# A change to a kernel

A Trainium2 kernel in raw Bass. Each change is traced through the code before it is run; then its result is given, and at the end why.

## The inputs

From the reference program:

~~~python
kernel_name = 'mk_flamingo_gated_d1_seqx_r4_4ac406'
~~~

The reference program's inputs, by name, type and shape:

~~~text
x: float32 [128, 128, 256]
ctx_1024: float32 [128, 128, 256]
fside_Bx16xSxS2_0: float32 [128, 16, 128, 128]
g_xattn: float32 [1]
g_ffn: float32 [1]
L0_xattn_Wq: float32 [256, 256]
L0_xattn_bq: float32 [256]
L0_xattn_Aq: float32 [8, 256]
L0_xattn_Bq: float32 [256, 8]
L0_xattn_Wk: float32 [256, 256]
L0_xattn_bk: float32 [256]
L0_xattn_Ak: float32 [8, 256]
L0_xattn_Bk: float32 [256, 8]
L0_xattn_Wv: float32 [256, 256]
L0_xattn_bv: float32 [256]
L0_xattn_Av: float32 [8, 256]
L0_xattn_Bv: float32 [256, 8]
L0_ffn_Wg: float32 [256, 8]
L0_ffn_bg: float32 [8]
L0_ffn_W1: float32 [8, 256, 256]
L0_ffn_b1: float32 [8, 256]
L0_ffn_W2: float32 [8, 256, 256]
L0_ffn_b2: float32 [8, 256]
~~~

## The kernel

This version passes the check below. Parts that the changes do not touch are left out, as marked.

~~~python
from contextlib import ExitStack
import concourse.bass as bass
from concourse import mybir
F32 = mybir.dt.float32
I32 = mybir.dt.int32
BF16 = mybir.dt.bfloat16
ALU = mybir.AluOpType
ACT = mybir.ActivationFunctionType
AX = mybir.AxisListType
P = 128
N = 128
HID = 256
KC = HID // P
HEADS = 16
D = HID // HEADS
RANK = 8
LORA = 16.0 / RANK
EXPERTS = 8
EPS = 1e-5
TOKENS = N * P
U = 8
FT = 256
HALVES = FT // P
TILES = 72
FU = 8
NO_TOKEN = 1 << 20
STRIDE = TOKENS + FT
DUMMY = EXPERTS * STRIDE
ROW = 272
KINDS = 2 * EXPERTS
TO_FT = float(3 << 30)
CELL = 32
STRIP = 32
STRIPS = P // STRIP
C_ID, C_TRI, C_ONE, C_RUN, C_BASE = 0, 128, 256, 384, 416
C_HALF = 448
C_ODD, C_EVEN = 449, 450
C_PART = 451
C_TAKE = 454
C_EB = 486
C_JUMP = 494
C_NEXT = 510
C_ROW = 526
C_ACC = 527
C_END = 567
class At:
    def __init__(self, i, k, width):
        self.i, self.k, self.width = i, k, width
    def slot(self, m):
        return self.k % m
    def n(self, mul=1, add=0):
        v = self.k * mul + add
        return self.i * (self.width * mul) + v
    def per(self, m, mul=1, add=0):
        v = (self.k // m) * mul + add
        return self.i * (self.width // m * mul) + v
    def minus(self, lag):
        return At(self.i, self.k - lag, self.width)
    def reached(self, least):
        return not isinstance(self.i, int) or self.i * self.width + self.k >= least
def run_steps(eng, first, last, width, loop_rounds, body, heads=None):
    a, b = loop_rounds
    for s in range(first, a * width):
        body(0, s)
    with eng.bass.Fori(a, b, engines=bass.OrderedEngineSet([eng.engine]), head_slot=heads) as i:
        for k in range(width):
            body(i, k)
    for s in range(b * width, last + 1):
        body(0, s)
def flamingo_block(nc, x, ctx_in, bias, g_xattn, g_ffn, wqT, bq, aq, bqT, wkT, bk, ak, bkT, wvT, bv, av, bvT,
                   wg, bg, w1, w2, b2, consts, ids_const, out):
    ctx = ExitStack()
    with ctx:
        def sb(name, shape, dt=F32):
            return ctx.enter_context(nc.sbuf_tensor(name, shape, dt))
        def sem(name):
            return ctx.enter_context(nc.semaphore(name))
        rows_dram = nc.dram_tensor("rows_dram", (DUMMY + FT, ROW), F32, kind="Internal").ap()
        b2_dram = nc.dram_tensor("b2_dram", (EXPERTS, 3, HID), BF16, kind="Internal").ap()
        cst = sb("cst", [P, C_END])
        ids8 = sb("ids8", [P, 8])
        vacant = sb("vacant", [P, 2 * ROW])
        ident, tri, ones = cst[:, C_ID:C_ID + P], cst[:, C_TRI:C_TRI + P], cst[:, C_ONE:C_ONE + P]
        minus_half = sb("minus_half", [P, 1])
        take = cst[:, C_TAKE:C_TAKE + 32]
        half_rows = [cst[:, C_EVEN:C_EVEN + 1], cst[:, C_ODD:C_ODD + 1]]
        run_on = cst[:, C_RUN:C_RUN + 32]
        add_on = cst[:, C_ACC:C_ACC + 40]
        ebase = cst[:, C_BASE:C_BASE + 32].rearrange("p (j e) -> p j e", e=EXPERTS)
        W = {w: sb(f"w{w}", [P, KC, HID]) for w in "qkv"}
        A = {w: sb(f"a{w}", [RANK, HID]) for w in "qkv"}
        B = {w: sb(f"b{w}", [RANK, HID]) for w in "qkv"}
        bq_col = sb("bq_col", [P, KC])
        bk_col = sb("bk_col", [P, KC])
        bk_half = sb("bk_half", [P, 2, KC])
        bv_3, bv_rest = sb("bv_3", [3, HID]), sb("bv_rest", [3, 2, HID])
        bv_parts = sb("bv_parts", [3, 3, HID], BF16)
        bv_sum = sb("bv_sum", [3, 2, HID], BF16)
        bv_rows = sb("bv_rows", [P, HID], BF16)
        top3 = sb("top3", [P, P], BF16)
        bg_all = sb("bg_all", [P, EXPERTS])
        wg_sb = sb("wg_sb", [P, KC, EXPERTS])
        g_raw = sb("g_raw", [P, 2])
        tg = sb("tg", [P, 2])
        x_sb = sb("x_sb", [P, 8, HID])
        ctx_sb = sb("ctx_sb", [P, 4, HID])
        sc = sb("sc", [P, 4, HEADS * P])
        xn = sb("xn", [P, 2, HID])
        XT = sb("XT", [P, 2, 2 * KC, 2 * P])
        QT = sb("QT", [P, 2, KC, 2 * P])
        KT = sb("KT", [P, 2, KC, 2, 2, P])
        V = sb("V", [P, 8, HEADS, CELL])
        PT = sb("PT", [P, 2, HEADS * P])
        OT = sb("OT", [P, HEADS // 4 * P])
# ... lines 115 to 121 left out
        LT = sb("LT", [P, P])
# ... lines 123 to 125 left out
        L = sb("L", [P, 4, EXPERTS])
# ... lines 127 to 129 left out
        SEEN = [tally[:, 1 - g, 4:44] for g in range(2)]
        SUMS = [tally[:, g, 0:40] for g in range(2)]
        OH = [z.rearrange("p (e j) -> p j e", j=5)[:, 1:5, :] for z in SEEN]
        CNT = [z.rearrange("p (e j) -> p j e", j=5) for z in SUMS]
# ... lines 134 to 160 left out
        bank = [ctx.enter_context(nc.psum_tensor(f"bank{i}", [P, 512], F32)) for i in range(8)]
        b_s, b_t = bank[0:4], bank[4:6]
        b_x, b_o = bank[6], bank[7]
        b_v, b_x2 = b_s[2], b_s[3]
# ... lines 165 to 169 left out
        s_cst, s_id, s_b, s_g, s_set, s_warm = (sem(t) for t in ("s_cst", "s_id", "s_b", "s_g", "s_set", "s_warm"))
        s_bv, s_b2, b2_out = sem("s_bv"), sem("s_b2"), sem("b2_out")
        vacant_ok, vacant_out, tail_out = sem("vacant_ok"), sem("vacant_out"), sem("tail_out")
        s_setp, s_setd, s_seta, s_setg = sem("s_setp"), sem("s_setd"), sem("s_seta"), sem("s_setg")
        s_set3, s_setb, s_setr, s_ones = sem("s_set3"), sem("s_setb"), sem("s_setr"), sem("s_ones")
        x_in = [sem(f"x_in{i}") for i in range(8)]
        ctx_inn = [sem(f"ctx_in{i}") for i in range(4)]
        bias_in = [sem(f"bias_in{i}") for i in range(4)]
        st_ok, mv_ok = [sem(f"st_ok{i}") for i in range(2)], [sem(f"mv_ok{i}") for i in range(2)]
        ve_ok, rs_ok, xn_ok, xn2_ok = (sem(t) for t in ("ve_ok", "rs_ok", "xn_ok", "xn2_ok"))
        shift_ok = [sem(f"shift_ok{i}") for i in range(2)]
        xt_ready, xt_evac = sem("xt_ready"), sem("xt_evac")
        v_ready, v_evac = sem("v_ready"), sem("v_evac")
        q_ready, q_evac, k_ready, k_evac = sem("q_ready"), sem("q_evac"), sem("k_ready"), sem("k_evac")
        s_ready, s_used, max_ok, sub_ok = sem("s_ready"), sem("s_used"), sem("max_ok"), sem("sub_ok")
        tr_ready, pt_ready = sem("tr_ready"), sem("pt_ready")
        o_ready, y_ok = sem("o_ready"), sem("y_ok")
        ot_ready, ot_evac = sem("ot_ready"), sem("ot_evac")
        rden_ok, x2_ok = sem("rden_ok"), sem("x2_ok")
        x2_out = [sem(f"x2_out{i}") for i in range(8)]
        x2t_ready, x2t_evac = sem("x2t_ready"), sem("x2t_evac")
        l_ok, lmax_ok, best_ok, run_ok, oh_ok, cnt_ok = (
            sem(t) for t in ("l_ok", "lmax_ok", "best_ok", "run_ok", "oh_ok", "cnt_ok"))
        id_ok = sem("id_ok")
        lt_ready, lt_evac, s_wg = sem("lt_ready"), sem("lt_evac"), sem("s_wg")
        pos_ok, where_ok, slotf_ok, slot_ok = (sem(t) for t in ("pos_ok", "where_ok", "slotf_ok", "slot_ok"))
        c_ready, s_tab, eb_ok, eb_ready, tab_ok = (
            sem(t) for t in ("c_ready", "s_tab", "eb_ok", "eb_ready", "tab_ok"))
        w1_in = [sem(f"w1_in{i}") for i in range(4)]
        w2_in = [sem(f"w2_in{i}") for i in range(4)]
        ids_ok, inv_ok, x2g_ok = sem("ids_ok"), sem("inv_ok"), sem("x2g_ok")
        xg_in = [sem(f"xg_in{i}") for i in range(8)]
        gt_ready, gt_evac, h_ready, h_ok, y_ready, og_ok = (
            sem(t) for t in ("gt_ready", "gt_evac", "h_ready", "h_ok", "y_ready", "og_ok"))
        og_out = [sem(f"og_out{i}") for i in range(2)]
        SETUP_DMAS = 4
        FIRST_DMAS = 2
        WARM = 12
        SETUP_V, SETUP_W = 2, 5
        BV_OPS = 7
        x_seq = x.rearrange("(a n) s h -> n s (a h)", a=1)
        ctx_seq = ctx_in.rearrange("(a n) s h -> n s (a h)", a=1)
        bias_seq = bias.rearrange("n h q k -> n q h k")
        out_rows = out.rearrange("n s h -> (n s) h")
        LOOP = (2, N // U - 1)
        FIRST, LAST = -6, N + 8
        FLOOP = (1, TILES // FU - 1)
        FFIRST, FLAST = -3, TILES + 1
        block = ctx.enter_context(nc.Block())
        def seq(i, k, lag):
            t = At(i, k - lag, U)
            if isinstance(i, int) and not 0 <= i * U + k - lag < N:
                return None
            return t
        def tile(i, k, lag):
            t = At(i, k - lag, FU)
            if isinstance(i, int) and not 0 <= i * FU + k - lag < TILES:
                return None
            return t
        def norms_at(i, k):
            which = [n for n, lag in enumerate((-5, 2)) if seq(i, k, lag)]
            return (which[0], which[-1] + 1) if which else None
        @block.sync
        def _(sp):
            def load(dst, src, done):
                sp.dma_start(dst, src).then_inc(done, 16)
            load(x_sb[:, 0, :], x_seq[0], x_in[0])
            load(cst[:, 0:P], consts[:, 0:P], s_id)
# ... lines 238 to 240 left out
            def step(i, k):
                t = seq(i, k, -6) if k > FIRST else None
                if t:
                    if t.reached(4):
                        sp.wait_ge(xt_ready, t.n(1, -3))
                        sp.nop(nofuse=True)
                    sp.dma_start(ctx_sb[:, t.slot(4), :], ctx_seq[t.n()]).then_inc(ctx_inn[t.slot(4)], 16)
                if t:
                    if t.reached(8):
                        sp.wait_ge(x2_ok, t.n(1, -7))
                        sp.nop(nofuse=True)
                        sp.wait_ge(xn_ok, t.n(1, -7))
                        sp.nop(nofuse=True)
                    sp.dma_start(x_sb[:, t.slot(8), :], x_seq[t.n()]).then_inc(x_in[t.slot(8)], 16)
                t = seq(i, k, -3)
                if t:
                    if t.reached(4):
                        sp.wait_ge(tr_ready, t.n(4, -12))
                        sp.nop(nofuse=True)
                    for h in range(0, HEADS, 8):
                        sp.dma_start(sc[:, t.slot(4), h * P:(h + 8) * P].rearrange("p (h k) -> p h k", h=8),
                                     bias_seq[t.n(), :, h:h + 8, :]).then_inc(bias_in[t.slot(4)], 16)
                if isinstance(i, int) and k == 2:
                    sp.wait_ge(vacant_ok, 3)
                    sp.dma_start(rows_dram[DUMMY:DUMMY + FT, :].rearrange("(p a) r -> p (a r)", p=P),
                                 vacant[:]).then_inc(vacant_out, 16)
                    sp.wait_ge(s_b2, 4)
                    sp.dma_start(b2_dram, b2_parts[:]).then_inc(b2_out, 16)
            step(0, FIRST + 1)
            load(cst[:, P:C_END], consts[:, P:C_END], s_cst)
            load(bv_3[:], bv.partition_broadcast(3), s_b)
            load(bq_col[:], bq, s_b)
            load(bk_col[:], bk, s_b)
            for k in range(FIRST + 2, -1):
                step(0, k)
            load(wg_sb[:], wg, s_set)
            load(bg_all[:], bg.partition_broadcast(P), s_set)
            load(ids8[:], ids_const, s_set)
            load(b2_all[:], b2, s_set)
            run_steps(sp, -1, LAST, U, LOOP, step)
            for q in x2_out:
                sp.wait_ge(q, 16 * (N // 8))
            sp.wait_ge(vacant_out, 16)
# ... lines 284 to 316 left out
        def _(pool):
            nc.gpsimd.memset(minus_half[:], -0.5).then_inc(s_setg, 1)
            nc.gpsimd.memset(x2n[:, :, HID:ROW], 0.0).then_inc(s_setg, 1)
            pool.wait_ge(s_setg, 2)
            def subtract_max(t, h):
                pool.wait_ge(max_ok, t.n(2, h + 1))
                s = sc[:, t.slot(4), 1024 * h:1024 * h + 1024].rearrange("p (h k) -> p h k", h=8)
                m = negmax[:, t.slot(2), 8 * h:8 * h + 8].unsqueeze(2).broadcast_to([P, 8, P])
                nc.gpsimd.tensor_tensor(s, s, m, ALU.add).then_inc(sub_ok, 1)
            def step(i, k):
                cur = seq(i, k, 0)
                if cur:
                    subtract_max(cur, 0)
                    subtract_max(cur, 1)
                norms = norms_at(i, k)
                if norms:
                    a, b = norms
                    here, row = At(i, k, U), (k - 2) % 8
                    ahead, done = seq(i, k, -5), seq(i, k, 2)
                    if done and done.reached(8):
                        pool.wait_ge(x2_out[row], done.per(8, 16))
                    if ahead:
                        pool.wait_ge(mv_ok[0], ahead.n(1, 1))
                    if done:
                        pool.wait_ge(mv_ok[1], done.n(1, 1))
                    pool.nop(nofuse=True)
                    nc.gpsimd.tensor_scalar(ve[:, a:b], mv[:, a:b, 1], EPS, None, ALU.add).then_inc(ve_ok, 1)
                    pool.wait_ge(ve_ok, here.n(1, 6))
                    nc.gpsimd.tensor_tensor(ln[:, row, a:b, 0], ve[:, a:b], minus_half.broadcast_to([P, b - a]),
                                            ALU.pow).then_inc(rs_ok, 1)
                    pool.wait_ge(rs_ok, here.n(1, 6))
                    pool.nop(nofuse=True)
                    for n in range(a, b):
                        nc.gpsimd.tensor_scalar(ln[:, row, n, 1:2], ln[:, row, n, 0:1], mv[:, n, 0:1], -1.0,
                                                ALU.mult, ALU.mult).then_inc(shift_ok[n], 1)
                t = seq(i, k, 9)
                if t:
                    pool.wait_ge(slot_ok, t.per(4, 1, 1))
                    pool.wait_ge(id_ok, t.per(4, 1, 1))
                    pool.wait_ge(xn2_ok, t.n(1, 1))
                    pool.nop(nofuse=True)
                    g, j = t.k // 4 % 2, t.slot(4)
                    nc.gpsimd.indirect_dma_start(
                        rows_dram, bass.IndirectOffsetOnAxis(ap=slot_i[:, g, j:j + 1], axis=0),
                        x2n[:, t.slot(8), :], None).then_inc(x2_out[t.slot(8)], 16)
            for k in range(FIRST, 0):
                step(0, k)
            nc.gpsimd.memset(b2_sb[:], 0.0).then_inc(s_setg, 1)
            run_steps(pool, 0, LAST, U, LOOP, step)
            def fstep(i, k):
                t = tile(i, k, 2)
                if t:
                    pool.wait_ge(ids_ok, t.n(1, 1))
                    pool.wait_ge(og_ok, t.n(1, 1))
                    pool.nop(nofuse=True)
                    for a in range(HALVES):
                        nc.gpsimd.indirect_dma_start(
                            out_rows, bass.IndirectOffsetOnAxis(ap=ids[:, t.slot(8), a:a + 1], axis=0),
                            og[:, t.slot(2), a, :], None, bounds_check=TOKENS - 1, oob_is_err=False
                        ).then_inc(og_out[t.slot(2)], 16)
            run_steps(pool, FFIRST, FLAST, FU, FLOOP, fstep)
        @block.tensor
        def _(pe):
            mm = nc.tensor.matmul
            pe.wait_ge(s_warm, 1)
            for n in range(WARM):
                mm(bank[7][:, 0:P], xgT[:, 0, 0, 0:P], xgT[:, 0, 0, 0:P], start=True, stop=True)
            for n, w in enumerate("vqk"):
                pe.wait_ge(s_ab[w], 16 * 2)
                for c in range(KC):
                    ins = mm(bank[n][:, c * HID:(c + 1) * HID], A[w][:, c * P:(c + 1) * P], B[w][:],
                             start=True, stop=True)
                ins.then_inc(s_setp, 1)
            pe.wait_ge(s_id, 16)
            def scores(t):
                pair, sq = t.k // 2 % 2, t.slot(2)
                if sq == 0:
                    pe.wait_ge(q_evac, t.per(2, 1, 1))
                    pe.wait_ge(k_evac, t.per(2, 1, 1))
                if t.reached(1):
                    pe.wait_ge(s_used, t.n(4))
                for c in range(KC):
                    for j in range(STRIPS):
                        rows = slice(STRIP * j, STRIP * j + STRIP)
                        ins = mm(b_s[j][:, 2 * P * c:2 * P * c + 2 * P], QT[rows, pair, c, P * sq:P * sq + P],
                                 KT[rows, pair, c, sq].rearrange("p e k -> p (e k)"), start=True, stop=True,
                                 tile_position=(STRIP * j, 0))
                        if c == KC - 1:
                            ins.then_inc(s_ready, 1)
            def turn(t, q, lt=None):
                if q % 2 == 0:
                    pe.wait_ge(sub_ok, t.n(2, q // 2 + 1))
                if q >= 2 or t.reached(1):
                    pe.wait_ge(pt_ready, t.n(4, q - 1))
                if q == 1 and lt:
                    pe.wait_ge(lt_evac, lt.per(4, 1, 1))
                for h in range(4):
                    o = 512 * q + P * h
                    ins = nc.tensor.transpose(b_t[q % 2][:, P * h:P * h + P], sc[:, t.slot(4), o:o + P], ident)
                ins.then_inc(tr_ready, 1)
            def project(w, t, first, ready):
                if not t.reached(1):
                    pe.wait_ge(s_setd, SETUP_W)
                pe.wait_ge(xt_evac, t.n(1, 2))
                for o in range(KC):
                    for c in range(KC):
                        ins = mm(b_s[o][:, 0:2 * P], W[w][:, c, o * P:o * P + P],
                                 XT[:, t.k // 2 % 2, first + c, :], start=(c == 0), stop=(c == KC - 1))
                    ins.then_inc(ready, 1)
            def step(i, k):
                nxt, val, qry, ky, cur, prev, fin, old, gate, grp = (
                    seq(i, k, lag) for lag in (-4, -3, -2, -1, 0, 1, 2, 3, 4, 5))
                was_gate = seq(i, k, 5)
                if cur:
                    pe.wait_ge(v_evac, val.n() if val else N)
# ... lines 432 to 470 left out
                if grp and grp.slot(4) == 3:
# ... lines 472 to 474 left out
                    pe.wait_ge(cnt_ok, grp.per(4, 1, 1))
                    mm(pos_ps, tri, OH[g], start=True, stop=False)
                    ins = mm(pos_ps, ones, CNT[g][:, 0:4, :], start=False, stop=True)
                if ins:
                    ins.then_inc(o_ready, 1)
                elif gate or grp:
                    pe.nop(nofuse=True).then_inc(o_ready, 1)
                if cur and (qry or ky):
                    pe.wait_ge(s_used, cur.n(4, 2))
                if qry and qry.slot(2) == 0:
                    if qry.reached(2):
                        pe.wait_ge(k_evac, qry.per(2))
                    project("q", qry, 0, q_ready)
                if ky and ky.slot(2) == 0:
                    pe.wait_ge(q_evac, ky.per(2, 1, 1))
                    project("k", ky, KC, k_ready)
                if val and not val.reached(1):
                    pe.wait_ge(s_bv, BV_OPS + 1)
                    pe.wait_ge(s_setd, SETUP_V)
                if val:
                    pair, tok = val.k // 2 % 2, P * val.slot(2)
                    pe.wait_ge(xt_evac, val.n(1, 1))
                    if cur:
                        pe.wait_ge(s_used, cur.n(4, 3))
                    elif val.reached(1):
                        pe.wait_ge(v_evac, val.n())
                    mm(b_v[:, 0:HID], top3[:], bv_rows[:], start=True, stop=False)
                    for c in range(KC):
                        ins = mm(b_v[:, 0:HID], XT[:, pair, KC + c, tok:tok + P], W["v"][:, c, :],
                                 start=False, stop=(c == KC - 1))
                    ins.then_inc(v_ready, 1)
                if old:
                    pe.wait_ge(xn2_ok, old.n(1, 1))
                    if cur:
                        pe.wait_ge(s_used, cur.n(4, 4))
                    else:
                        pe.wait_ge(s_used, 4 * N)
                        pe.wait_ge(x2t_evac, old.n())
                    for c in range(KC):
                        ins = nc.tensor.transpose(b_x2[:, c * P:c * P + P],
                                                  xn2[:, old.slot(8), c * P:c * P + P], ident)
                    ins.then_inc(x2t_ready, 1)
                if nxt:
                    pe.wait_ge(xn_ok, nxt.n(1, 1))
                    pe.wait_ge(ctx_inn[nxt.slot(4)], nxt.per(4, 16, 16))
                    if nxt.reached(1):
# ... lines 521 to 534 left out
            pe.wait_ge(pos_ok, N // 4)
            mm(b_o[:, 0:EXPERTS], ones, CNT[(N // 4 - 1) % 2][:, 4, :], start=True, stop=True).then_inc(c_ready, 1)
            pe.wait_ge(eb_ok, 1)
            for n in range(2):
# ... lines 539 to 579 left out
        def _(act):
# ... lines 581 to 584 left out
            act.wait_ge(s_g, 16 * FIRST_DMAS)
            nc.scalar.activation(tg[:], g_raw[:], ACT.Tanh).then_inc(s_seta, 1)
            def queries(t):
                pair = t.k // 2 % 2
                if t.reached(4):
                    act.wait_ge(s_ready, t.n(4, -8))
                if not t.reached(1):
                    act.wait_ge(s_setb, 3)
                for o in range(KC):
                    act.wait_ge(q_ready, t.per(2, KC, o + 1))
                    ins = nc.scalar.activation(QT[:, pair, o, :], b_s[o][:, 0:2 * P],
                                               ACT.Identity, bias=bq_col[:, o:o + 1])
                ins.then_inc(q_evac, 1)
            def keys(t):
                pair = t.k // 2 % 2
                if t.reached(4):
                    act.wait_ge(s_ready, t.n(4, -8))
                for o in range(KC):
                    act.wait_ge(k_ready, t.per(2, KC, o + 1))
                    for e in range(2):
                        ins = nc.scalar.activation(
                            KT[:, pair, o, :, e, :], b_s[o][:, 0:2 * P].rearrange("p (s k) -> p s k", s=2),
                            ACT.Identity, bias=bk_half[:, e, o:o + 1], scale=half_rows[e])
                ins.then_inc(k_evac, 1)
            def normalise(t, n, row, rows, dst, done, turned):
                act.wait_ge(shift_ok[n], t.n(1, 1))
                if t.reached(2):
                    act.wait_ge(turned, t.n(1, -1))
                nc.scalar.activation(dst, rows, ACT.Identity, bias=ln[:, row, n, 1:2],
                                     scale=ln[:, row, n, 0:1]).then_inc(done, 1)
            def probs(t, q):
                act.wait_ge(tr_ready, t.n(4, q + 1))
                if q == 0 and t.reached(2):
                    act.wait_ge(ot_ready, t.n(1, -1))
                nc.scalar.activation(PT[:, t.slot(2), 512 * q:512 * q + 512], b_t[q % 2][:],
                                     ACT.Exp).then_inc(pt_ready, 1)
            def step(i, k):
                nxt, val, qry, ky, prev, fin, old, gate = (seq(i, k, lag) for lag in (-4, -3, -2, -1, 1, 2, 3, 4))
                if gate and gate.slot(4) == 3:
                    act.wait_ge(lt_ready, gate.per(4, 1, 1))
                    if gate.reached(4):
                        act.wait_ge(l_ok, gate.per(4))
                    nc.scalar.copy(LT[:], b_lt).then_inc(lt_evac, 1)
                if fin:
                    act.wait_ge(ot_ready, fin.n(1, 1))
                    if fin.reached(1):
                        act.wait_ge(o_ready, fin.n())
                    nc.scalar.copy(OT[:], b_x[:]).then_inc(ot_evac, 1)
                if old:
                    normalise(old, 1, (k - 3) % 8, x2[:, old.slot(2), :], xn2[:, old.slot(8), :], xn2_ok, x2t_ready)
                if nxt:
                    normalise(nxt, 0, (k - 3) % 8, x_sb[:, nxt.slot(8), :], xn[:, nxt.slot(2), :], xn_ok, xt_ready)
                if prev:
                    probs(prev, 0)
                    probs(prev, 1)
                if qry and qry.slot(2) == 0:
                    queries(qry)
                if ky and ky.slot(2) == 0:
                    keys(ky)
                if val:
                    act.wait_ge(v_ready, val.n(1, 1))
                    if val.reached(8):
                        act.wait_ge(ot_ready, val.n(1, -7))
                    nc.scalar.copy(V[:, val.slot(8), :, 0:D],
                                   b_v[:, 0:HID].rearrange("p (h d) -> p h d", d=D)).then_inc(v_evac, 1)
                if old:
                    act.wait_ge(x2t_ready, old.n(1, 1))
                    if old.reached(8):
                        act.wait_ge(lt_ready, old.per(4, 1, -1))
                    nc.scalar.copy(x2T[:, old.slot(8)], b_x2[:, 0:HID].rearrange("p (c t) -> p c t", t=P)
                                   ).then_inc(x2t_evac, 1)
                if nxt:
                    pair, tok = nxt.k // 2 % 2, P * nxt.slot(2)
                    act.wait_ge(xt_ready, nxt.n(1, 1))
                    if nxt.reached(4):
                        act.wait_ge(k_ready, nxt.per(2, KC, -KC))
                    nc.scalar.copy(XT[:, pair, :, tok:tok + P],
                                   b_x[:].rearrange("p (c t) -> p c t", t=P)).then_inc(xt_evac, 1)
                if prev:
                    probs(prev, 2)
                    probs(prev, 3)
            run_steps(act, FIRST, LAST, U, LOOP, step)
            def fstep(i, k):
                t = tile(i, k, -1)
                if t:
                    act.wait_ge(gt_ready, t.n(1, 1))
                    if t.reached(2):
                        act.wait_ge(h_ready, t.n(1, -1))
                    nc.scalar.copy(xgT[:, t.slot(2)], bank[t.slot(2)][:].rearrange("p (c t) -> p c t", t=FT)
                                   ).then_inc(gt_evac, 1)
                t = tile(i, k, 0)
                if t:
                    act.wait_ge(h_ready, t.n(1, 1))
                    if t.reached(2):
                        act.wait_ge(y_ready, t.n(1, -1))
                    for o in range(KC):
                        ins = nc.scalar.activation(hT[:, t.slot(2), o, :],
                                                   bank[2 + t.slot(2)][:, FT * o:FT * o + FT], ACT.Gelu,
                                                   bias=w1_sb[:, t.slot(4), KC * HID + o:KC * HID + o + 1])
                    ins.then_inc(h_ok, 1)
            run_steps(act, FFIRST, FLAST, FU, FLOOP, fstep)
        @block.vector
        def _(dve):
            def clear():
                nc.vector.memset(top3[:], 0.0).then_inc(s_set3, 1)
                nc.vector.memset(bv_rows[:], 0.0).then_inc(s_set3, 1)
                dve.wait_ge(s_set3, 1)
                nc.vector.memset(top3[0:3, :], 1.0).then_inc(s_set3, 1)
                for n in range(4):
                    nc.vector.memset(V[:, 2 * n:2 * n + 2, :, D:CELL], 1.0).then_inc(s_ones, 1)
            def split_bv():
                dve.wait_ge(s_b, 16 * 3)
                dve.wait_ge(s_cst, 16)
                dve.wait_ge(s_seta, 1)
                nc.vector.tensor_scalar(bv_3[:], bv_3[:], tg[0:3, 0:1], None, ALU.mult).then_inc(s_bv, 1)
                nc.vector.tensor_scalar(bq_col[:], bq_col[:], D ** -0.5, None, ALU.mult).then_inc(s_setb, 1)
                for e in range(2):
                    nc.vector.tensor_scalar(bk_half[:, e, :], bk_col[:], half_rows[e], None, ALU.mult).then_inc(s_setb, 1)
                dve.wait_ge(s_bv, 1)
                nc.vector.tensor_copy(bv_parts[:, 0, :], bv_3[:]).then_inc(s_bv, 1)
                dve.wait_ge(s_bv, 2)
                nc.vector.tensor_tensor(bv_rest[:, 0, :], bv_3[:], bv_parts[:, 0, :], ALU.subtract).then_inc(s_bv, 1)
                dve.wait_ge(s_bv, 3)
                nc.vector.tensor_copy(bv_parts[:, 1, :], bv_rest[:, 0, :]).then_inc(s_bv, 1)
                dve.wait_ge(s_bv, 4)
                nc.vector.tensor_tensor(bv_parts[:, 2, :], bv_rest[:, 0, :], bv_parts[:, 1, :], ALU.subtract).then_inc(s_bv, 1)
                nc.vector.tensor_scalar(bv_sum[:, 0, :], bv_parts[:, 0, :], cst[0:3, C_PART:C_PART + 1], None,
                                        ALU.mult).then_inc(s_bv, 1)
                dve.wait_ge(s_bv, 6)
                nc.vector.scalar_tensor_tensor(out=bv_sum[:, 1, :], in0=bv_parts[:, 1, :],
                                               scalar=cst[0:3, C_PART + 1:C_PART + 2], in1=bv_sum[:, 0, :],
                                               op0=ALU.mult, op1=ALU.add).then_inc(s_bv, 1)
                dve.wait_ge(s_bv, 7)
                dve.wait_ge(s_set3, 3)
                nc.vector.scalar_tensor_tensor(out=bv_rows[0:3, :], in0=bv_parts[:, 2, :],
                                               scalar=cst[0:3, C_PART + 2:C_PART + 3], in1=bv_sum[:, 1, :],
                                               op0=ALU.mult, op1=ALU.add).then_inc(s_bv, 1)
            def merge_weights():
                dve.wait_ge(s_seta, 1)
                for n, w in enumerate("vqk"):
                    dve.wait_ge(s_setp, n + 1)
                    dve.wait_ge(s_w[w], 16)
                    nc.vector.scalar_tensor_tensor(out=W[w][:], in0=bank[n][:].rearrange("p (c h) -> p c h", c=KC),
                                                   scalar=LORA, in1=W[w][:], op0=ALU.mult, op1=ALU.add).then_inc(s_setd, 1)
                    if w == "v":
                        dve.wait_ge(s_setd, 1)
                        dve.wait_ge(s_ones, 4)
                        nc.vector.tensor_scalar(W["v"][:], W["v"][:], tg[:, 0:1], None, ALU.mult).then_inc(s_setd, 1)
                    if w == "q":
                        dve.wait_ge(s_setd, 3)
                        nc.vector.tensor_scalar(W["q"][:], W["q"][:], D ** -0.5, None, ALU.mult).then_inc(s_setd, 1)
            def set_up_routing():
                nc.vector.memset(tally[:], 0.0).then_inc(s_setr, 1)
                nc.vector.memset(wg_pad[:], 0.0).then_inc(s_wg, 1)
                nc.vector.memset(zero16[:], 0.0).then_inc(s_setr, 1)
                nc.vector.memset(terms[:], 0.0).then_inc(s_tab, 1)
                nc.vector.memset(size[:], 0.0).then_inc(s_setr, 1)
                nc.vector.memset(vacant[:], 0.0).then_inc(vacant_ok, 1)
                dve.wait_ge(vacant_ok, 1)
                nc.vector.memset(vacant[:].rearrange("p (a r) -> p a r", a=HALVES)[:, :, HID], float(NO_TOKEN)
                                 ).then_inc(vacant_ok, 1)
                nc.vector.memset(vacant[:].rearrange("p (a r) -> p a r", a=HALVES)[:, :, HID + 5], 1.0
                                 ).then_inc(vacant_ok, 1)
                dve.wait_ge(s_set, 16 * SETUP_DMAS)
                dve.wait_ge(s_setr, 3)
                dve.wait_ge(s_setg, 2)
                nc.vector.tensor_copy(x2id, ids8[:]).then_inc(s_setr, 1)
                nc.vector.tensor_copy(b2_parts[:, 0, :], b2_all[:]).then_inc(s_b2, 1)
                dve.wait_ge(s_wg, 1)
                nc.vector.tensor_copy(wg_pad[:, :, 0:EXPERTS], wg_sb[:]).then_inc(s_wg, 1)
            def split_b2():
                dve.wait_ge(s_b2, 1)
                nc.vector.tensor_tensor(b2_rest[:], b2_all[:], b2_parts[:, 0, :], ALU.subtract).then_inc(s_b2, 1)
                dve.wait_ge(s_b2, 2)
                nc.vector.tensor_copy(b2_parts[:, 1, :], b2_rest[:]).then_inc(s_b2, 1)
                dve.wait_ge(s_b2, 3)
                nc.vector.tensor_tensor(b2_parts[:, 2, :], b2_rest[:], b2_parts[:, 1, :], ALU.subtract).then_inc(s_b2, 1)
            def add_bias(t, q):
                if q == 0:
                    dve.wait_ge(bias_in[t.slot(4)], t.per(4, 32, 32))
                dve.wait_ge(s_ready, t.n(4, q + 1))
                s = sc[:, t.slot(4), 512 * q:512 * q + 512]
                nc.vector.tensor_tensor(s, b_s[q][:], s, ALU.add).then_inc(s_used, 1)
            def row_max(t, h):
                dve.wait_ge(s_used, t.n(4, 2 * h + 2))
                if h == 0 and t.reached(2):
                    dve.wait_ge(sub_ok, t.n(2, -2))
                nc.vector.tensor_reduce(
                    negmax[:, t.slot(2), 8 * h:8 * h + 8],
                    sc[:, t.slot(4), 1024 * h:1024 * h + 1024].rearrange("p (h k) -> p h k", h=8),
                    AX.X, ALU.max, negate=True).then_inc(max_ok, 1)
            def stats(t, n):
                if t and n == 0:
                    if t.reached(1):
                        dve.wait_ge(mv_ok[0], t.n())
                    dve.wait_ge(x_in[t.slot(8)], t.per(8, 16, 16))
                    nc.vector.bn_stats(st[:, 0, :], x_sb[:, t.slot(8), :]).then_inc(st_ok[0], 1)
                if t and n == 1:
                    if t.reached(1):
                        dve.wait_ge(mv_ok[1], t.n())
                    dve.wait_ge(x2_ok, t.n(1, 1))
                    nc.vector.bn_stats(st[:, 1, :], x2[:, t.slot(2), :]).then_inc(st_ok[1], 1)
            def aggregate(t, n):
                if t:
                    dve.wait_ge(st_ok[n], t.n(1, 1))
                    if t.reached(1):
                        dve.wait_ge(shift_ok[n], t.n())
                    dve.nop(nofuse=True)
                    nc.vector.bn_aggr(mv[:, n, :], st[:, n, :]).then_inc(mv_ok[n], 1)
            def pick_experts(t):
# ... lines 795 to 801 left out
                nc.vector.tensor_tensor_scan(run[:], run_on, best[:].rearrange("p j e -> p (j e)"), 0.0,
                                             ALU.mult, ALU.add).then_inc(run_ok, 1)
                dve.wait_ge(run_ok, g)
                h = t.k // 4 % 2
# ... lines 806 to 808 left out
                dve.wait_ge(oh_ok, g)
                nc.vector.tensor_tensor_scan(SUMS[h], add_on, SEEN[h], 0.0, ALU.mult, ALU.add).then_inc(cnt_ok, 1)
            def list_slots(t):
                g = t.per(4, 1, 1)
                dve.wait_ge(pos_ok, g)
                nc.vector.tensor_tensor(where[:], where[:], OH[t.k // 4 % 2], ALU.mult).then_inc(where_ok, 1)
                dve.wait_ge(where_ok, g)
                nc.vector.tensor_reduce(slot_f[:], where[:], AX.X, ALU.add).then_inc(slotf_ok, 1)
                dve.wait_ge(slotf_ok, g)
                nc.vector.tensor_copy(slot_i[:, t.k // 4 % 2, :], slot_f[:]).then_inc(slot_ok, 1)
                h = t.slot(8) - 3
                nc.vector.tensor_scalar(x2id[:, h:h + 4], x2id[:, h:h + 4], float(8 * P), None, ALU.add).then_inc(id_ok, 1)
            def step(i, k):
                cur, done, gate, ahead = seq(i, k, 0), seq(i, k, 2), seq(i, k, 4), seq(i, k, -5)
                grp, was_grp = seq(i, k, 5), seq(i, k, 6)
                here = At(i, k, U)
                if grp and grp.slot(4) == 3:
                    pick_experts(grp)
                if was_grp and was_grp.slot(4) == 3:
                    list_slots(was_grp)
                if cur:
                    add_bias(cur, 0)
                    add_bias(cur, 1)
                    row_max(cur, 0)
                    add_bias(cur, 2)
                    add_bias(cur, 3)
                    row_max(cur, 1)
                if here.reached(2) and (gate or done or grp):
                    dve.wait_ge(o_ready, here.n(1, -1))
                    if gate and gate.slot(4) == 3:
                        if gate.reached(4):
                            dve.wait_ge(best_ok, gate.per(4))
                        nc.vector.tensor_tensor(L[:], log_ps, bg_all[:].unsqueeze(1).broadcast_to([P, 4, EXPERTS]),
                                                ALU.add).then_inc(l_ok, 1)
                    if grp and grp.slot(4) == 3:
                        nc.vector.tensor_tensor(where[:], pos_ps, ebase, ALU.add).then_inc(pos_ok, 1)
                    if done:
                        nc.vector.reciprocal(rden[:], o_ps[:, :, D]).then_inc(rden_ok, 1)
                        stats(ahead, 0)
                        dve.wait_ge(rden_ok, done.n(1, 1))
                        y = o_ps[:, :, 0:D]
                        nc.vector.tensor_tensor(y, y, rden[:].unsqueeze(2).broadcast_to([P, HEADS, D]),
                                                ALU.mult).then_inc(y_ok, 1)
                        aggregate(ahead, 0)
                        dve.wait_ge(y_ok, done.n(1, 1))
                        if done.reached(2):
                            dve.wait_ge(xn2_ok, done.n(1, -1))
                        nc.vector.tensor_tensor(x2[:, done.slot(2), :].rearrange("p (h d) -> p h d", d=D), y,
                                                x_sb[:, done.slot(8), :].rearrange("p (h d) -> p h d", d=D),
                                                ALU.add).then_inc(x2_ok, 1)
                if not done:
                    stats(ahead, 0)
                    aggregate(ahead, 0)
                stats(done, 1)
                aggregate(done, 1)
            nc.vector.memset(xgT[:], 0.0).then_inc(s_warm, 1)
            step(0, FIRST)
            step(0, FIRST + 1)
            clear()
            step(0, FIRST + 2)
            merge_weights()
            split_bv()
            for k in range(FIRST + 3, 0):
                step(0, k)
            set_up_routing()
            split_b2()
            run_steps(dve, 0, LAST, U, LOOP, step, {dve.engine: 0})
            full, part = size[:, 1:1 + EXPERTS], size[:, 1 + EXPERTS:1 + KINDS]
            dve.wait_ge(s_tab, 1)
            nc.vector.tensor_copy(terms[:, 1, KINDS:KINDS + 1], j256).then_inc(s_tab, 1)
            dve.wait_ge(c_ready, 1)
            nc.vector.tensor_copy(cnt[:], b_o[:, 0:EXPERTS]).then_inc(s_tab, 1)
            dve.wait_ge(s_tab, 3)
            nc.vector.tensor_scalar(rest[:], cnt[:], (FT - 1) / 2, TO_FT, ALU.subtract, ALU.add).then_inc(s_tab, 1)
            nc.vector.tensor_tensor(tail_i[:], cnt[0:1, :], cst[0:1, C_EB:C_EB + EXPERTS], ALU.add).then_inc(s_tab, 1)
            dve.wait_ge(s_tab, 4)
            nc.vector.tensor_scalar(full, rest[:], TO_FT, None, ALU.subtract).then_inc(s_tab, 1)
            dve.wait_ge(s_tab, 6)
            nc.vector.tensor_tensor(part, cnt[:], full, ALU.is_gt).then_inc(s_tab, 1)
            dve.wait_ge(s_tab, 7)
            nc.vector.tensor_scalar(part, part, float(FT), None, ALU.mult).then_inc(s_tab, 1)
            dve.wait_ge(s_tab, 8)
            nc.vector.tensor_tensor_scan(end[:], size[:, 1:1 + KINDS], zero16[:], 0.0, ALU.add, ALU.add
                                         ).then_inc(s_tab, 1)
            nc.vector.tensor_tensor(step_up[:], full, size[:, 0:EXPERTS], ALU.subtract).then_inc(s_tab, 1)
            nc.vector.tensor_tensor(jump[:], cst[:, C_JUMP:C_JUMP + KINDS], size[:, 1:1 + KINDS], ALU.subtract
                                    ).then_inc(s_tab, 1)
            dve.wait_ge(s_tab, 9)
            nc.vector.tensor_scalar(past[:], end[:], j256, None, ALU.is_le).then_inc(s_tab, 1)
            dve.wait_ge(s_tab, 11)
            nc.vector.tensor_tensor(jump[:, EXPERTS - 1:KINDS - 1], jump[:, EXPERTS - 1:KINDS - 1], step_up[:], ALU.add
# ... lines 900 to 903 left out
            dve.wait_ge(s_tab, 13)
            nc.vector.tensor_tensor(terms[:, 1, 0:KINDS], past[:], jump[:], ALU.mult).then_inc(s_tab, 1)
            dve.wait_ge(s_tab, 15)
            nc.vector.tensor_reduce(tile_eb[:], terms[:], AX.X, ALU.add).then_inc(eb_ok, 1)
            dve.wait_ge(eb_ready, 1)
            nc.vector.tensor_scalar(tile_tab[:], b_o[0:1, P:3 * P].rearrange("p (n j) -> p n j", n=2), float(DUMMY), None,
                                    ALU.min).then_inc(tab_ok, 1)
            def fstep(i, k):
                t = tile(i, k, 2)
                if t:
# ... lines 914 to 917 left out
                    nc.vector.scalar_tensor_tensor(out=og[:, t.slot(2)].rearrange("p a h -> p (a h)"),
                                                   in0=bank[6 + t.slot(2)][:], scalar=tg[:, 1:2],
                                                   in1=x2g[:, t.slot(2)].rearrange("p a h -> p (a h)"),
                                                   op0=ALU.mult, op1=ALU.add).then_inc(og_ok, 1)
                t = tile(i, k, -1)
                if t:
# ... lines 924 to 927 left out
                if t:
# ... lines 929 to 931 left out
                    for a in range(HALVES):
                        nc.vector.tensor_scalar(x2g[:, t.slot(2), a, :], xg[:, t.slot(8), a, 0:HID],
                                                xg[:, t.slot(8), a, HID + 6:HID + 7], inv[:, t.slot(8), a:a + 1],
                                                ALU.subtract, ALU.mult).then_inc(x2g_ok, 1)
            run_steps(dve, FFIRST, FLAST, FU, FLOOP, fstep)
def kernel(**inputs):
# ... lines 938 to 941 left out
    def chunks(m):
        return np.ascontiguousarray(m.reshape(KC, P, -1).transpose(1, 0, 2))
# ... lines 944 to 947 left out
    def strips(m):
        m = m.reshape(-1, STRIPS, KC, 2, D).transpose(0, 2, 1, 3, 4)
        return np.ascontiguousarray(m.reshape(-1, HID))
# ... lines 951 to 972 left out
    c[:, C_RUN:C_RUN + 32] = np.tile(np.arange(EXPERTS) > 0, 4)
    c[:, C_ACC:C_ACC + 40] = np.tile(np.arange(5) > 0, EXPERTS)
    c[:, C_BASE:C_BASE + 32] = np.tile(np.arange(EXPERTS) * STRIDE, 4)
# ... lines 976 to 988 left out
    aps = [nc.dram_tensor(f"in_{n}", arrays[n].shape, mybir.dt.from_np(arrays[n].dtype), kind="ExternalInput").ap()
           for n in order]
    out = nc.dram_tensor("out_0", (N, P, HID), F32, kind="ExternalOutput").ap()
# ... lines 992 to 995 left out
~~~

## The check

Each version is built for the chip and then run in the instruction-level simulator with its race detector on. The run must end, and the outputs must be finite and agree with the reference within bounds. A version can fail by a data race, a semaphore race, a deadlock, NaN or inf, wrong values, a read of memory that it has not written, or a refusal by the build. The simulator fills memory that was never written with NaN and refuses most reads of bytes that still belong to an earlier tile.

## Change 1, to the kernel above

~~~diff
--- before.py
+++ after.py
@@ -93,10 +93,7 @@
         bq_col = sb("bq_col", [P, KC])
         bk_col = sb("bk_col", [P, KC])
         bk_half = sb("bk_half", [P, 2, KC])
-        bv_3, bv_rest = sb("bv_3", [3, HID]), sb("bv_rest", [3, 2, HID])
-        bv_parts = sb("bv_parts", [3, 3, HID], BF16)
-        bv_sum = sb("bv_sum", [3, 2, HID], BF16)
-        bv_rows = sb("bv_rows", [P, HID], BF16)
+        bv_all = sb("bv_all", [P, HID])
         top3 = sb("top3", [P, P], BF16)
         bg_all = sb("bg_all", [P, EXPERTS])
         wg_sb = sb("wg_sb", [P, KC, EXPERTS])
@@ -190,7 +187,7 @@
         x2t_ready, x2t_evac = sem("x2t_ready"), sem("x2t_evac")
         l_ok, lmax_ok, best_ok, run_ok, oh_ok, cnt_ok = (
             sem(t) for t in ("l_ok", "lmax_ok", "best_ok", "run_ok", "oh_ok", "cnt_ok"))
-        id_ok = sem("id_ok")
+        id_ok, xb_ok = sem("id_ok"), sem("xb_ok")
         lt_ready, lt_evac, s_wg = sem("lt_ready"), sem("lt_evac"), sem("s_wg")
         pos_ok, where_ok, slotf_ok, slot_ok = (sem(t) for t in ("pos_ok", "where_ok", "slotf_ok", "slot_ok"))
         c_ready, s_tab, eb_ok, eb_ready, tab_ok = (
@@ -206,7 +203,6 @@
         FIRST_DMAS = 2
         WARM = 12
         SETUP_V, SETUP_W = 2, 5
-        BV_OPS = 7
         x_seq = x.rearrange("(a n) s h -> n s (a h)", a=1)
         ctx_seq = ctx_in.rearrange("(a n) s h -> n s (a h)", a=1)
         bias_seq = bias.rearrange("n h q k -> n q h k")
@@ -268,7 +264,7 @@
                     sp.dma_start(b2_dram, b2_parts[:]).then_inc(b2_out, 16)
             step(0, FIRST + 1)
             load(cst[:, P:C_END], consts[:, P:C_END], s_cst)
-            load(bv_3[:], bv.partition_broadcast(3), s_b)
+            load(bv_all[:], bv.partition_broadcast(P), s_b)
             load(bq_col[:], bq, s_b)
             load(bk_col[:], bk, s_b)
             for k in range(FIRST + 2, -1):
@@ -349,6 +345,14 @@
                     for n in range(a, b):
                         nc.gpsimd.tensor_scalar(ln[:, row, n, 1:2], ln[:, row, n, 0:1], mv[:, n, 0:1], -1.0,
                                                 ALU.mult, ALU.mult).then_inc(shift_ok[n], 1)
+                t = seq(i, k, -3)
+                if t:
+                    pool.wait_ge(xn_ok, t.n(1, 1))
+                    if not t.reached(1):
+                        pool.wait_ge(s_bv, 1)
+                    pool.nop(nofuse=True)
+                    nc.gpsimd.tensor_tensor(x_sb[:, t.slot(8), :], x_sb[:, t.slot(8), :], bv_all[:], ALU.add
+                                            ).then_inc(xb_ok, 1)
                 t = seq(i, k, 9)
                 if t:
                     pool.wait_ge(slot_ok, t.per(4, 1, 1))
@@ -489,7 +493,6 @@
                     pe.wait_ge(q_evac, ky.per(2, 1, 1))
                     project("k", ky, KC, k_ready)
                 if val and not val.reached(1):
-                    pe.wait_ge(s_bv, BV_OPS + 1)
                     pe.wait_ge(s_setd, SETUP_V)
                 if val:
                     pair, tok = val.k // 2 % 2, P * val.slot(2)
@@ -498,10 +501,9 @@
                         pe.wait_ge(s_used, cur.n(4, 3))
                     elif val.reached(1):
                         pe.wait_ge(v_evac, val.n())
-                    mm(b_v[:, 0:HID], top3[:], bv_rows[:], start=True, stop=False)
                     for c in range(KC):
                         ins = mm(b_v[:, 0:HID], XT[:, pair, KC + c, tok:tok + P], W["v"][:, c, :],
-                                 start=False, stop=(c == KC - 1))
+                                 start=(c == 0), stop=(c == KC - 1))
                     ins.then_inc(v_ready, 1)
                 if old:
                     pe.wait_ge(xn2_ok, old.n(1, 1))
@@ -687,38 +689,18 @@
         def _(dve):
             def clear():
                 nc.vector.memset(top3[:], 0.0).then_inc(s_set3, 1)
-                nc.vector.memset(bv_rows[:], 0.0).then_inc(s_set3, 1)
                 dve.wait_ge(s_set3, 1)
                 nc.vector.memset(top3[0:3, :], 1.0).then_inc(s_set3, 1)
                 for n in range(4):
                     nc.vector.memset(V[:, 2 * n:2 * n + 2, :, D:CELL], 1.0).then_inc(s_ones, 1)
-            def split_bv():
+            def scale_biases():
                 dve.wait_ge(s_b, 16 * 3)
                 dve.wait_ge(s_cst, 16)
                 dve.wait_ge(s_seta, 1)
-                nc.vector.tensor_scalar(bv_3[:], bv_3[:], tg[0:3, 0:1], None, ALU.mult).then_inc(s_bv, 1)
+                nc.vector.tensor_scalar(bv_all[:], bv_all[:], tg[:, 0:1], None, ALU.mult).then_inc(s_bv, 1)
                 nc.vector.tensor_scalar(bq_col[:], bq_col[:], D ** -0.5, None, ALU.mult).then_inc(s_setb, 1)
                 for e in range(2):
                     nc.vector.tensor_scalar(bk_half[:, e, :], bk_col[:], half_rows[e], None, ALU.mult).then_inc(s_setb, 1)
-                dve.wait_ge(s_bv, 1)
-                nc.vector.tensor_copy(bv_parts[:, 0, :], bv_3[:]).then_inc(s_bv, 1)
-                dve.wait_ge(s_bv, 2)
-                nc.vector.tensor_tensor(bv_rest[:, 0, :], bv_3[:], bv_parts[:, 0, :], ALU.subtract).then_inc(s_bv, 1)
-                dve.wait_ge(s_bv, 3)
-                nc.vector.tensor_copy(bv_parts[:, 1, :], bv_rest[:, 0, :]).then_inc(s_bv, 1)
-                dve.wait_ge(s_bv, 4)
-                nc.vector.tensor_tensor(bv_parts[:, 2, :], bv_rest[:, 0, :], bv_parts[:, 1, :], ALU.subtract).then_inc(s_bv, 1)
-                nc.vector.tensor_scalar(bv_sum[:, 0, :], bv_parts[:, 0, :], cst[0:3, C_PART:C_PART + 1], None,
-                                        ALU.mult).then_inc(s_bv, 1)
-                dve.wait_ge(s_bv, 6)
-                nc.vector.scalar_tensor_tensor(out=bv_sum[:, 1, :], in0=bv_parts[:, 1, :],
-                                               scalar=cst[0:3, C_PART + 1:C_PART + 2], in1=bv_sum[:, 0, :],
-                                               op0=ALU.mult, op1=ALU.add).then_inc(s_bv, 1)
-                dve.wait_ge(s_bv, 7)
-                dve.wait_ge(s_set3, 3)
-                nc.vector.scalar_tensor_tensor(out=bv_rows[0:3, :], in0=bv_parts[:, 2, :],
-                                               scalar=cst[0:3, C_PART + 2:C_PART + 3], in1=bv_sum[:, 1, :],
-                                               op0=ALU.mult, op1=ALU.add).then_inc(s_bv, 1)
             def merge_weights():
                 dve.wait_ge(s_seta, 1)
                 for n, w in enumerate("vqk"):
@@ -851,6 +833,7 @@
                                                 ALU.mult).then_inc(y_ok, 1)
                         aggregate(ahead, 0)
                         dve.wait_ge(y_ok, done.n(1, 1))
+                        dve.wait_ge(xb_ok, done.n(1, 1))
                         if done.reached(2):
                             dve.wait_ge(xn2_ok, done.n(1, -1))
                         nc.vector.tensor_tensor(x2[:, done.slot(2), :].rearrange("p (h d) -> p h d", d=D), y,
@@ -867,7 +850,7 @@
             clear()
             step(0, FIRST + 2)
             merge_weights()
-            split_bv()
+            scale_biases()
             for k in range(FIRST + 3, 0):
                 step(0, k)
             set_up_routing()
~~~

### Trace

1. The diff, hunk by hunk.
 - Buffers: `bv_3`, `bv_rest`, `bv_parts`, `bv_sum` and `bv_rows` go; `bv_all` [128,256] F32 comes. `top3` stays.
 - Semaphores: `xb_ok` is new. The constant `BV_OPS` goes.
 - sync: `load(bv_all[:], bv.partition_broadcast(P), s_b)` replaces the 3-row load.
 - gpsimd `step`: at lag -3, an in-place add of `bv_all` into `x_sb[:, t.slot(8), :]`, incrementing `xb_ok`.
 - tensor: the `s_bv` wait and the bias matmul into `b_v` (bank 2) go; `start` becomes `c == 0`.
 - vector: the `bv_rows` memset and the bf16 split chain go; one scaling of `bv_all` by `tg[:, 0:1]` remains, with `s_bv` reaching 1.
 - vector `step`: a wait on `xb_ok` before `x2`.

2. Arithmetic. Before, V had tg·bv added through PSUM. `V[..., D:CELL]` is 1.0, so `o_ps[:, :, D]` is the sum of the probabilities, and y is multiplied by its reciprocal. The weights then sum to 1, so a constant added to V emerges as that constant on y. Now `x2 = y + (x + tg·bv)`. `W["v"]` is still scaled by `tg[:, 0:1]`, so both parts carry the gate once. In columns, `b_v` is split as `(h d)`, and `x2` and `x_sb` are split as `(h d)` too. Q and K are re-ordered by `strips`: its natural head index is 4·strip + 2·c + e, which is the order in which bank j holds the scores, so heads come out natural. The lines that move y into `o_ps`, and the host lines that prepare `bv`, are partly left out; the printed ones show one order. Values agree to fp32 rounding.

3. Does anyone read the altered `x_sb` expecting the raw x? The printed readers are `bn_stats` (DVE), `normalise(nxt, 0, ...)` (ACT) and the `x2` add (DVE). For sequence 0, ACT's normalise waits `shift_ok[0] >= 1`. That comes from Pool after `mv_ok[0] >= 1`, which comes from `bn_aggr` after `st_ok[0] >= 1` from `bn_stats`. The Pool add waits `xn_ok >= 1`, incremented by that normalise. So both raw reads finish before the write, and the DMA (`x_in`) precedes both by the same chain. LayerNorm therefore sees the unbiased x.

4. Indices by hand. `seq(i, k, -3)` is `At(i, k+3, 8)`.
 - k = -3, i = 0: sequence 0, slot 0, `xn_ok >= 1`, and `s_bv >= 1` because `t.reached(1)` is false.
 - Loop, i = 2, k = 7: sequence 26, slot 10 % 8 = 2, `xn_ok >= 27`.
 - Last loop trip, i = 14, k = 7: sequence 122, below 128.
 - Tail, k = 124: sequence 127, slot 7, `xn_ok >= 128`; k = 125 gives None.
 `xb_ok` thus ends at 128. DVE at k = 2 waits `xb_ok >= 1` for sequence 0, and at k = 129 waits 128. Each count has its increments, all from one Pool instruction in order.

5. Can the new Pool wait close a cycle? At step k, Pool waits for the normalise of k+3, issued in ACT step k-1. ACT there needs `shift_ok[0]` of k+3 (Pool step k-2), `shift_ok[1]` of k-4 (Pool step k-2), `xt_ready` of the transposes two sequences back, and `ot_ready` of k-3. Score work for sequences up to k-1 uses `sub_ok` from Pool steps no later than k-1. Also, earlier in its own step k, Pool already waits `mv_ok[1]` for k-2. That needs DVE's `x2` of k-2, thus y from `o_ps`, whose OT copy is ACT step k's `fin` branch, after ACT step k-1. So in the steady state the new wait asks for something already implied. Some PE lines of `step` are left out; the printed lag pattern shows no edge from Pool step k back to ACT step k-1.

6. Prologue. Pool k = -3 waits `s_bv >= 1`. DVE reaches `scale_biases` after `step(0, -4)` and `merge_weights`. `scale_biases` waits `s_b >= 48`, `s_cst` and `s_seta`. The three `s_b` loads are issued by sync after `step(0, -5)`, which only loads sequence 1 and waits nothing of Pool. `merge_weights` waits `s_setp`, from PE before any step. Pool steps -6 to -4 add nothing new. DVE's steps before `scale_biases` need `mv`/`shift` traffic of sequence 0, which Pool serves at step -5; `aggregate` at step -4 (sequence 1) needs `shift_ok[0] >= 1` from Pool step -5. No loop forms.

7. DVE's new wait. At step k it needs `xb_ok` of k-2, from Pool step k-5. Pool step k-5 needs DVE only up to about step k-5. It cannot stall the pair.

8. Slot reuse. Sync overwrites slot t % 8 after `x2_ok >= t-7`, that is, once `x2` of t-8 is done. That `x2` waited `xb_ok` of t-8, so the Pool write and DVE's read both precede the DMA. For t = 8: `x2_ok >= 1`, after `xb_ok >= 1`.

9. Pool neighbours. The instruction before writes `ln`, the following indirect DMA reads `slot_i` and `x2n`; none touches `x_sb`. Both inputs are SBUF F32 and each core works its own partitions. GPSIMD touches no PSUM here, which the Trainium skill's PSUM page forbids. In-place addition has the same offsets for input and output.

10. PSUM. Does `b_v` still begin cleanly? The c = 0 matmul now has `start=True` and c = 1 `start=False`; the Trainium skill's PSUM page says the first matmul of a group clears the bits of the bank and overwrites. The other users of bank 2 are guarded by the retained `s_used` waits.

11. Waits that went with the removed blocks. PE's wait on `s_bv >= 8` also carried the order of `top3`, through `s_set3 >= 3`, and of `cst`.
 - `cst`: PE's `tri` and `ones` reads wait `cnt_ok`, from DVE after `scale_biases` waited `s_cst`. ACT's `half_rows` follow `s_setb >= 3`, issued after the same wait.
 - `top3`: its last printed write now raises `s_set3` to 2, which no printed line awaits. Its reader is not printed now, since the feed-forward PE lines are left out. DVE is strict FIFO, and `dve.wait_ge(s_ones, 4)` covers memsets issued behind it, before `s_setd` reaches 2; the kernel relies on such completion order on ACT, where only the last of several activations increments `q_evac`. PE waits `s_setd >= 2`. A small doubt stays, not a printed fault.

12. Space and legality. Per partition 1024 + 2048 + 1536 + 1024 + 512 = 6144 bytes leave and 1024 come. One semaphore is added. `tg[:, 0:1]` is a [P,1] scalar on matching partitions, ordered by `s_seta`.

13. Weighing. The riskiest access is Pool's overwrite of `x_sb` between its LayerNorm readers and the residual reader; `pool.wait_ge(xn_ok, t.n(1, 1))` closes one side and `dve.wait_ge(xb_ok, done.n(1, 1))` the other. The remaining doubt is the unawaited `top3` memset, possible as a data race only. The forecast is a pass.

Verdict before the run: it passes the check (chance of passing: 84 in 100).

### Result

The version failed with a data race.

~~~text
PsumBankConflict: PSUM bank conflict (core 0): PE WRITE(bank2) and the earlier DVE READ(bank2) both use PSUM bank 2, partitions 0-31, and nothing orders them: the earlier instruction is DVE instruction #16 and engine PE is only synchronized with DVE instructions through #13.
Prior Instruction I-7846 : DVE TensorScalarPtr wait:S[s_wk]>=16 out=[dt.float32@wk_set:[[512, 128], [1, 512]]] in=[dt.float32@bank2_set:[[512, 128], [1, 512]], 2, dt.float32@wk_set:[[512, 128], [1, 512]]] op0=AluOpType.mult reverse0=False op1=AluOpType.add reverse1=False apply_transpose=False is_tensor_scalar_addr=False is_scalar_tensor_tensor=True is_tensor_tensor_scan=False negate_second_output=False  update:S[s_setd]++1
Current Instruction I-2998 :  PE Matmult wait:S[xt_evac]>=1 out=[dt.float32@bank2_set:[[512, 128], [1, 256]]] in=[dt.float32@wv_set:[[512, 128], [1, 256]], dt.float32@XT_set+512:[[2048, 128], [1, 128]]] start_tensor_calc=True stop_tensor_calc=False tile_size=(128, 128) tile_position=(0, 0) 
~~~

## Trying a fix

The message pairs two users of PSUM bank 2. DVE #16 reads it in `merge_weights`: the third weight of "vqk", `k`, merges `bank[2]` and raises `s_setd` to 5. The PE `Matmult` is the first value projection into `b_v`, also bank 2. PE has waited only for `SETUP_V`, 2, the scaling of `W["v"]`, DVE #13; the q merge, q scaling and k merge follow as #14 to #16. Before, `pe.wait_ge(s_bv, BV_OPS + 1)` covered this read, since `split_bv` followed `merge_weights` on DVE. Deleting that wait set the fault off. A repair can order the k merge before PE's first `b_v` write; waiting for `SETUP_W`, 5, names that read directly. Projections into banks 0 and 1 already wait for `SETUP_W`, and no other printed place shows the slip.

~~~diff
--- before.py
+++ after.py
@@ -494,5 +494,5 @@
                     project("k", ky, KC, k_ready)
                 if val and not val.reached(1):
-                    pe.wait_ge(s_setd, SETUP_V)
+                    pe.wait_ge(s_setd, SETUP_W)
                 if val:
                     pair, tok = val.k // 2 % 2, P * val.slot(2)
~~~

The fifth increment of `s_setd` comes from the k merge itself, so its read of bank 2 ends before the first `b_v` matmul; the count is exactly five. `merge_weights` needs only the early `s_setp` matmuls and weight loads, and the old wait stood later on DVE, so no cycle arises. The earlier `top3` memsets also precede it. What remains is a hidden fault in the new Pool add, or a routing choice moved by rounding; both look unlikely. Chance of passing: 90 in 100.

The patched version passed the check.

The run confirms that waiting for the k merge clears the conflict and shows no second fault; no chip run was made. The patch cures it. The first V projection now waits for the q and k merges, which the kernel before the change also made it do through `s_bv`. Adding `pe.wait_ge(s_bv, 1)` there would be another way to order the two, since DVE issues that increment after the k merge; it was not run. The forecast's "needs only the early `s_setp` matmuls and weight loads" is false: `merge_weights` also waits for `s_seta` and `s_ones`.

## Why change 1 failed

The rule comes from the code and the message; the Trainium skill's PSUM page says a TensorE write and a VectorE read on one bank and quadrant at once raise an error. The removed `s_bv` wait ordered them. A write that landed before the read would also overwrite half of the k product before it is merged. The same overlap could happen on a chip; no chip run is shown.

The trace in hindsight. Step 10 went wrong: "The other users of bank 2 are guarded by the retained `s_used` waits." The setup user was not visited. At sequence 0 there is no `cur`, and `val.reached(1)` is false, so neither `s_used` nor `v_evac` is waited at all. Writing out `bank[n]` for v, q, k against `b_v` would have shown the gap.

Step 11 set out to list what the removed `s_bv` wait carried, but named only `top3` and `cst`. It omitted other work that DVE had issued before `split_bv`, including the k merge.

Its remaining doubt about `top3` was misplaced. Counting DVE compute instructions from the `xgT` memset, those memsets are #4 and #5, and the message reports PE synchronized through #13. The patched version keeps those lines unchanged. Step 13 therefore weighed the wrong residual risk.

To carry over. When a change drops a wait together with the work it served, list everything the signalling engine had issued or waited for before that increment, and check each PSUM bank used by setup code against the first later writer of the same bank.
